# A change to a kernel

A Trainium2 kernel in Tile for eight cores. Each change is traced through the code before it is run; then its result is given, and at the end why.

## The inputs

From the reference program:

~~~python
kernel_name = 'mk_seq_preln_d1_jaxref_r8_90a8a0'
~~~

The reference program's inputs, by name, type and shape, before any split over the cores:

~~~text
L0_attn_hidden_states: bfloat16 [4, 512, 512]
L0_attn_Wq: bfloat16 [4096, 512]
L0_attn_Wk: bfloat16 [1024, 512]
L0_attn_Wv: bfloat16 [1024, 512]
L0_attn_Wo: bfloat16 [512, 4096]
L0_attn_Wg: bfloat16 [4096, 512]
L0_attn_Win: bfloat16 [32, 512]
L0_attn_dt_bias: bfloat16 [32]
L0_attn_A_log_bias: bfloat16 [32]
L0_attn_gnorm_w: bfloat16 [128]
L0_ffn_W: bfloat16 [512, 512]
L0_ffn_b: bfloat16 [512]
L0_ffn_Wq: bfloat16 [256, 512]
L0_ffn_Wk: bfloat16 [256, 512]
L0_ffn_A: bfloat16 [8, 16, 512]
L0_ffn_Bm: bfloat16 [8, 512, 16]
~~~

## The kernel

This version passes the check below.

~~~python
import numpy as np
import concourse.bass as bass
from concourse import mybir
from contextlib import ExitStack
F32 = mybir.dt.float32
BF = mybir.dt.bfloat16
FH = mybir.dt.float16
AF = mybir.ActivationFunctionType
OP = mybir.AluOpType
AX = mybir.AxisListType
GROUPS = [list(range(8))]
RANK = ("core_a", "core_b", "hbm")
NLE = "natural_log_exp_and_others"
def input_shard_spec():
    return {
        "L0_attn_hidden_states": (None, RANK, None),
        "L0_attn_Wq": (RANK, None),
        "L0_attn_Wk": (RANK, None),
        "L0_attn_Wv": (RANK, None),
        "L0_attn_Wg": (RANK, None),
        "L0_attn_Wo": (None, RANK),
        "L0_attn_Win": (RANK, None),
        "L0_attn_dt_bias": (RANK,),
        "L0_attn_A_log_bias": (RANK,),
        "L0_ffn_W": (RANK, None),
        "L0_ffn_Wq": (RANK, None),
        "L0_ffn_Wk": (RANK, None),
        "L0_ffn_A": (RANK, None, None),
        "L0_ffn_Bm": (RANK, None, None),
    }
def _bf16(a):
    import ml_dtypes
    return np.ascontiguousarray(a).astype(ml_dtypes.bfloat16)
def _tables():
    l = np.arange(512, dtype=np.float32)
    inv = (1.0 / 10000.0 ** (np.arange(0, 128, 2, dtype=np.float32) / 128)).astype(np.float32)
    ang = (inv[:, None] * l[None, :]).astype(np.float32)
    cos = np.concatenate([np.cos(ang), np.cos(ang)], 0)
    sin = np.concatenate([-np.sin(ang), np.sin(ang)], 0)
    rope = np.stack([cos, sin], 1).astype(np.float16)
    eye = np.eye(128, dtype=np.float32)
    one = np.ones((128, 128), np.float32)
    tri = np.triu(one)
    low = np.tril(one, -1)
    f32 = np.stack([eye, tri, low, one, -tri], 1)
    bft = _bf16(np.concatenate([eye, one / 128], 1))
    k = np.arange(64)
    j = np.arange(128)
    dl = np.ones((80, 256), np.float16)
    dl[:64, :128] = np.minimum(j, 64)[None, :] == k[:, None] + 1
    dl[:64, 128:] = j[None, :] - 64 == k[:, None]
    dr = np.zeros((80, 4, 128), np.float16)
    dr[:64, :, :64] = np.where(k[:, None] + 1 > k[None, :], -60000.0, 0.0)[:, None, :]
    dr[:64, :, 64:] = np.where(k[:, None] > k[None, :], -60000.0, 0.0)[:, None, :]
    for s in range(2):
        for h in range(4):
            dr[72 + s * 4 + h, h] = 1.0
    dtab = np.concatenate([dl, dr.reshape(80, 512)], 1)
    return rope, f32, bft, eye.astype(np.float16), dtab
def kernel(tc, ins, outs):
    nc = tc.nc
    ins = {k: v[tuple(slice(None) for _ in v.shape)] for k, v in ins.items()}
    E_ = mybir.EngineType
    with tc.manual_schedule(engines={E_.PE, E_.Activation, E_.DVE, E_.SP, E_.Pool}):
        _body(tc, nc, ins, outs[0])
def _body(tc, nc, ins, out):
    x = ins["L0_attn_hidden_states"]
    rope_np, f32_np, bft_np, eyeh_np, dt_np = _tables()
    rope_d = nc.inline_tensor(rope_np, name="ropetab")
    f_d = nc.inline_tensor(f32_np, name="f32tab")
    b_d = nc.inline_tensor(bft_np, name="bftab")
    h_d = nc.inline_tensor(eyeh_np, name="eyeh")
    d_d = nc.inline_tensor(dt_np, name="decaytab")
    def act(o, i, f, **kw):
        return nc.scalar.activation(out=o, in_=i, func=f, **kw)
    tt = nc.vector.tensor_tensor
    mm = nc.tensor.matmul
    NG = dict(skip_group_check=True)
    with ExitStack() as es:
        const = es.enter_context(tc.sbuf_pool(name="const", bufs=1))
        big = es.enter_context(tc.sbuf_pool(name="big", bufs=1))
        work = es.enter_context(tc.sbuf_pool(name="work", bufs=2))
        dram = es.enter_context(tc.tile_pool(name="dram", bufs=1, space=bass.MemoryType.DRAM))
        ps = es.enter_context(tc.psum_pool(name="ps", bufs=1))
        BANKS = {"A": 4, "py": 2, "pm": 2}
        def psum(tag, shape, dt=F32, name="pt"):
            return ps.tile(shape, dt, name=name, tag=tag, bufs=BANKS[tag])
        esA = ExitStack()
        pa = esA.enter_context(tc.sbuf_pool(name="phaseA", bufs=1))
        nc.scalar.preload_act_table_set(NLE)
        xo = [big.tile([128, 512], BF, name=f"xo{p}") for p in range(2)]
        for p in range(2):
            nc.sync.dma_start(out=xo[p][:], in_=x[2 * p : 2 * p + 2].rearrange("b q c -> (b q) c"))
        eyeh = const.tile([128, 128], FH, name="eyeh")
        nc.scalar.dma_start(out=eyeh[:], in_=h_d[:])
        ct = const.tile([128, 256], BF, name="ct")
        nc.sync.dma_start(out=ct[:], in_=b_d[:])
        ident = ct[:, 0:128]
        ones_m = ct[:, 128:256]
        wraw = big.tile([128, 16, 512], BF, name="wraw", tag="E")
        wq, wg, wkv = wraw[:, 0:4, :], wraw[:, 4:8, :], wraw[:, 12:14, :]
        win = pa.tile([4, 512], BF, name="win")
        nc.sync.dma_start(out=wkv[:, 0, :], in_=ins["L0_attn_Wk"])
        nc.sync.dma_start(out=wkv[:, 1, :], in_=ins["L0_attn_Wv"])
        nc.sync.dma_start(out=win[:], in_=ins["L0_attn_Win"])
        nc.sync.dma_start(out=wq, in_=ins["L0_attn_Wq"].rearrange("(t p) c -> p t c", p=128))
        cs = const.tile([128, 2, 512], FH, name="cs")
        nc.sync.dma_start(out=cs[:], in_=rope_d[:])
        sm = const.tile([128, 8], BF, name="sm")
        nc.gpsimd.dma_start(out=sm[:, 0:4], in_=ins["L0_attn_dt_bias"].unsqueeze(0).to_broadcast([128, 4]))
        nc.gpsimd.dma_start(out=sm[:, 4:8], in_=ins["L0_attn_A_log_bias"].unsqueeze(0).to_broadcast([128, 4]))
        gnb = const.tile([128, 1], BF, name="gnb")
        nc.gpsimd.dma_start(out=gnb[:], in_=ins["L0_attn_gnorm_w"].unsqueeze(1))
        ft = const.tile([128, 5, 128], F32, name="ft")
        LW = pa.tile([80, 16, 256], FH, name="LW")
        BD = pa.tile([80, 16, 512], FH, name="BD")
        fa = pa.tile([16, 512], BF, name="fa")
        fb = pa.tile([128, 4, 16], BF, name="fb")
        bias = const.tile([128, 512], BF, name="bias")
        def late_loads():
            q = nc.gpsimd
            wraw2 = pa.tile([128, 8, 512], BF, name="wraw2", tag="xv")
            wo, fl = wraw2[:, 0:4, :], wraw2[:, 4, :]
            q.dma_start(out=wo, in_=ins["L0_attn_Wo"].rearrange("(t p) c -> p t c", p=128))
            q.dma_start(out=fl[0:64], in_=ins["L0_ffn_W"])
            q.dma_start(out=fl[64:96], in_=ins["L0_ffn_Wq"])
            q.dma_start(out=fl[96:128], in_=ins["L0_ffn_Wk"])
            q.dma_start(out=fa[:], in_=ins["L0_ffn_A"].rearrange("e r c -> (e r) c"))
            q.dma_start(out=fb[:], in_=ins["L0_ffn_Bm"].rearrange("e (t p) r -> p (e t) r", p=128))
            q.dma_start(out=bias[:], in_=ins["L0_ffn_b"].unsqueeze(0).to_broadcast([128, 512]))
            return wo, fl
        eps = const.tile([128, 1], F32, name="eps")
        nc.vector.memset(eps[:], 1e-5)
        one1 = const.tile([128, 1], F32, name="one1")
        nc.vector.memset(one1[:], 1.0)
        def ln_stats(src):
            st = work.tile([128, 6], F32, name="st")
            mv = work.tile([128, 2], F32, name="mv")
            nc.vector.bn_stats(out=st[:], in_=src)
            nc.vector.bn_aggr(out=mv[:], in_=st[:])
            lv = work.tile([128, 1], F32, name="lv")
            act(lv[:], mv[:, 1:2], AF.Ln, bias=eps[:, 0:1])
            rs = work.tile([128, 1], F32, name="rs")
            act(rs[:], lv[:], AF.Exp, scale=-0.5)
            return mv, rs
        def ln_apply(src, dst, mv, rs):
            nc.vector.tensor_scalar(
                out=dst, in0=src, scalar1=mv[:, 0:1], scalar2=rs[:, 0:1], op0=OP.subtract, op1=OP.mult
            )
        xb = [big.tile([128, 8, 256], FH, name=f"xb{b}") for b in range(4)]
        lns = [ln_stats(xo[p][:]) for p in range(2)]
        snds = []
        def send_prep(p):
            xn = work.tile([128, 512], FH, name="xn")
            ln_apply(xo[p][:], xn[:], *lns[p])
            pt = psum("A", [128, 4, 128], FH, name="pxt")
            for kt in range(4):
                nc.tensor.transpose(out=pt[:, kt, :], in_=xn[:, kt * 128 : kt * 128 + 128], identity=eyeh[:])
            for b2 in range(2):
                snd = work.tile([128, 4, 64], FH, name="snd", bufs=4)
                nc.vector.tensor_copy(out=snd[:], in_=pt[:, :, 64 * b2 : 64 * b2 + 64])
                snds.append(snd)
        def bcasts(items):
            with tc.collective(
                replica_groups=GROUPS, shared_outs=[d for d, _, _ in items], sems=len(items)
            ) as cc:
                incs = [
                    cc.remote_dma_broadcast_einops(d, s_, remote_sem=sem, repeat=pat)
                    for (d, s_, pat), sem in zip(items, cc.sems)
                ]
                for (d, _, _), sem, inc in zip(items, cc.sems, incs):
                    cc.wait_inc(sem, inc, acquire=[d])
        send_prep(0)
        send_prep(1)
        bcasts([(xb[b][:], snds[b][:].rearrange("p k q -> p (k q)"), "R p f -> S p R f") for b in range(4)])
        nc.gpsimd.dma_start(out=ft[:], in_=f_d[:])
        nc.gpsimd.dma_start(out=LW[:], in_=d_d[:, 0:256].unsqueeze(1).to_broadcast([80, 16, 256]))
        nc.gpsimd.dma_start(out=BD[:], in_=d_d[:, 256:768].unsqueeze(1).to_broadcast([80, 16, 512]))
        nc.gpsimd.dma_start(out=wg, in_=ins["L0_attn_Wg"].rearrange("(t p) c -> p t c", p=128))
        def xT(b, kt):
            return xb[b][:, :, kt * 64 : kt * 64 + 64]
        wqT = big.tile([128, 4, 512], BF, name="wqT")
        wgT = big.tile([128, 4, 512], BF, name="wgT")
        wkT = big.tile([128, 4, 128], BF, name="wkT")
        wvT = big.tile([128, 4, 132], BF, name="wvT")
        woT = big.tile([128, 4, 512], BF, name="woT")
        gnw = const.tile([128, 1], F32, name="gnw")
        def tr4(srcs, n=128, rows=128):
            p = psum("A", [n, 4, rows], BF, name="pw")
            for j, s in enumerate(srcs):
                nc.tensor.transpose(out=p[:, j, :], in_=s, identity=ct[0:rows, 0:rows])
            return p
        def kts(s):
            return [s[:, kt * 128 : kt * 128 + 128] for kt in range(4)]
        nc.vector.tensor_copy(out=wkT[:], in_=tr4(kts(wkv[:, 0, :]))[:])
        nc.vector.tensor_copy(out=wvT[:, :, 0:128], in_=tr4(kts(wkv[:, 1, :]))[:])
        nc.vector.tensor_copy(out=wvT[:, :, 128:132], in_=tr4(kts(win[:]), rows=4)[:])
        def wq_tr(kt):
            p = tr4([wq[:, t, kt * 128 : kt * 128 + 128] for t in range(4)])
            d = wqT[:, kt, :].rearrange("p (a b) -> p a b", a=4)
            if kt % 2:
                nc.vector.tensor_copy(out=d, in_=p[:])
            else:
                nc.scalar.copy(out=d, in_=p[:])
        nc.vector.tensor_copy(out=gnw[:], in_=gnb[:])
        def wg_tr(kt):
            p = tr4([wg[:, t, kt * 128 : kt * 128 + 128] for t in range(4)])
            nc.scalar.copy(out=wgT[:, kt, :].rearrange("p (a b) -> p a b", a=4), in_=p[:])
        def wo_tr(h):
            p = tr4([wo[:, t, h * 128 : h * 128 + 128] for t in range(4)])
            act(woT[:, h, :].rearrange("p (a b) -> p a b", a=4), p[:], AF.Copy, scale=gnw[:, 0:1])
        fs = pa.tile([128, 4, 144], BF, name="fs")
        fbs = pa.tile([16, 512], BF, name="fbs")
        fwT = big.tile([128, 8, 576], BF, name="fwT")
        bmT = big.tile([128, 512], BF, name="bmT")
        def ffn_tr():
            nc.scalar.copy(out=fs[:, :, 0:128], in_=tr4(kts(fl))[:])
            nc.scalar.copy(out=fs[:, :, 128:144], in_=tr4(kts(fa[:]), rows=16)[:])
            nc.scalar.copy(
                out=fbs[:], in_=tr4([fb[:, t, :] for t in range(4)], n=16)[:].rearrange("p a b -> p (a b)")
            )
        qT = big.tile([128, 4, 4, 512], FH, name="qT")
        kT = big.tile([128, 4, 512], FH, name="kT")
        vsb = big.tile([128, 16, 128], BF, name="vsb")
        ktok = big.tile([128, 16, 128], FH, name="ktok")
        dz = const.tile([128, 16, 4], F32, name="dz")
        def mm4(p, lts, b):
            for kt in range(4):
                mm(p, lhsT=lts(kt), rhs=xT(b, kt), start=kt == 0, stop=kt == 3)
        def swap(raw, n):
            swp = pa.tile([128, 4, 512], FH, name="swp", bufs=2)
            nc.sync.dma_start(out=swp[0:64, 0:n], in_=raw[64:128, 0:n])
            nc.sync.dma_start(out=swp[64:128, 0:n], in_=raw[0:64, 0:n])
            return swp
        def rope(dst, raw, swp, n):
            tt(out=dst, in0=raw[:, 0:n], in1=cs[:, 0:1, :].to_broadcast([128, n, 512]), op=OP.mult)
            yield
            tt(out=swp[:, 0:n], in0=swp[:, 0:n], in1=cs[:, 1:2, :].to_broadcast([128, n, 512]), op=OP.mult)
            tt(out=dst, in0=dst, in1=swp[:, 0:n], op=OP.add)
            yield
        def k_proj(b, raw):
            p = psum("A", [128, 512], name="pk")
            mm4(p[:], lambda kt: wkT[:, kt, :], b)
            nc.scalar.copy(out=raw[:, b % 2, :], in_=p[:])
        def v_proj(b, xvf):
            for t2 in range(2):
                p = psum("A", [128, 2, 132], name="pv")
                for u in range(2):
                    t = 2 * t2 + u
                    for kt in range(4):
                        mm(
                            p[:, u, :], lhsT=xvf[:, kt, 128 * t : 128 * t + 128], rhs=wvT[:, kt, :],
                            start=kt == 0, stop=kt == 3,
                        )
                c = 4 * b + 2 * t2
                nc.vector.tensor_copy(out=dz[:, c : c + 2, :], in_=p[:, :, 128:132])
                nc.scalar.copy(out=vsb[:, c : c + 2, :], in_=p[:, :, 0:128])
        def k_tok(b):
            p = psum("A", [128, 4, 128], FH, name="pkt")
            for t in range(4):
                nc.tensor.transpose(out=p[:, t, :], in_=kT[:, b, t * 128 : t * 128 + 128], identity=eyeh[:])
            nc.vector.tensor_copy(out=ktok[:, 4 * b : 4 * b + 4, :], in_=p[:])
        ea = const.tile([128, 4], F32, name="ea")
        act(ea[:], sm[:, 4:8], AF.Exp)
        kropes = []
        for pr in range(2):
            raw = pa.tile([128, 4, 512], FH, name="raw", bufs=2)
            xvw = pa.tile([128, 2, 4, 512], FH, name="xv")
            for b in (2 * pr, 2 * pr + 1):
                nc.vector.tensor_copy(
                    out=xvw[:, b % 2].rearrange("p k (r q) -> p k r q", q=64),
                    in_=xb[b][:].rearrange("p r (k q) -> p k r q", q=64),
                )
                k_proj(b, raw)
                v_proj(b, xvw[:, b % 2])
                wq_tr(b)
            swp = swap(raw, 2)
            r = rope(kT[:, 2 * pr : 2 * pr + 2, :], raw, swp, 2)
            next(r)
            kropes.append(r)
        raws = {}
        def q_proj(b, hs):
            if b not in raws:
                raws[b] = pa.tile([128, 4, 512], FH, name="raw", bufs=2)
            for h in hs:
                p = psum("A", [128, 512], name="pq")
                mm4(p[:], lambda kt: wqT[:, kt, h * 128 : h * 128 + 128], b)
                nc.scalar.copy(out=raws[b][:, h, :], in_=p[:])
        gsd = dram.tile([2, 16, 4, 3, 128], FH, name="gsd")
        egd = dram.tile([16, 4, 128], FH, name="egd")
        eG = big.tile([128, 16, 512], FH, name="eG", tag="eG")
        wdec = const.tile([128, 16, 4], F32, name="wdec")
        dec = const.tile([128, 16, 4], F32, name="dec")
        def c64(name):
            return pa.tile([128, 16, 4], F32, name=name)
        def decays():
            z = c64("z")
            tt(out=z[:], in0=dz[:], in1=sm[:, 0:4].unsqueeze(1).to_broadcast([128, 16, 4]), op=OP.add)
            az = c64("az")
            nc.vector.scalar_tensor_tensor(out=az[:], in0=z[:], scalar=-1.0, in1=z[:], op0=OP.mult, op1=OP.min)
            ez = c64("ez")
            act(ez[:], az[:], AF.Exp)
            lz = c64("lz")
            act(lz[:], ez[:], AF.Ln, bias=one1[:, 0:1])
            yield
            dt = c64("dt")
            nc.vector.scalar_tensor_tensor(out=dt[:], in0=z[:], scalar=0.0, in1=lz[:], op0=OP.max, op1=OP.add)
            dtc = c64("dtc")
            nc.vector.tensor_scalar_max(out=dtc[:], in0=dt[:], scalar1=1e-19)
            l3 = pa.tile([128, 2, 64], F32, name="l3")
            act(l3[:], dtc[:].rearrange("p a b -> p (a b)").unsqueeze(1).to_broadcast([128, 2, 64]), AF.Ln)
            g = c64("g")
            nc.vector.scalar_tensor_tensor(
                out=g[:], in0=dt[:], scalar=-1.0, in1=ea[:].unsqueeze(1).to_broadcast([128, 16, 4]),
                op0=OP.mult, op1=OP.mult,
            )
            g3 = pa.tile([128, 2, 64], F32, name="g3")
            nc.vector.tensor_scalar_max(
                out=g3[:], in0=g[:].rearrange("p a b -> p (a b)").unsqueeze(1).to_broadcast([128, 2, 64]), scalar1=-200.0
            )
            yield
            g3f = g3[:].rearrange("p a b -> p (a b)")
            l3f = l3[:].rearrange("p a b -> p (a b)")
            pg = psum("pm", [128, 4, 128], name="pgt")
            pt = pg[:, 3, :].rearrange("p (w a b) -> p w a b", w=2, b=4)
            mm(pg[:, 0, :], lhsT=g3f, rhs=ft[:, 1, :], start=True, stop=True, **NG)
            mm(pg[:, 1, :], lhsT=g3f, rhs=ft[:, 4, :], start=False, stop=False, **NG)
            mm(pg[:, 1, :], lhsT=l3f, rhs=ft[:, 0, :], start=False, stop=True, **NG)
            mm(pg[:, 3, 0:64], lhsT=ft[:, 2, :], rhs=g3[:, 0, :], start=False, stop=True, **NG)
            mm(pg[:, 3, 64:128], lhsT=ft[:, 3, :], rhs=g3[:, 0, :], start=False, stop=True, **NG)
            gs = pa.tile([128, 3, 128], FH, name="gs")
            nc.vector.tensor_copy(out=gs[:, 0:2], in_=pg[:, 0:2, :])
            tt(out=gs[64:128, 0:2], in0=pg[64:128, 0:2, :], in1=gs[64:128, 0:2], op=OP.subtract)
            wd = c64("wd")
            tt(out=wd[:], in0=l3[:, 0, :].rearrange("p (a b) -> p a b", b=4), in1=pt[:, 0], op=OP.add)
            nc.vector.tensor_copy(out=gs[:, 2], in_=gs[:, 1])
            eg = pa.tile([64, 128], FH, name="eg")
            act(eg[:], pg[0:64, 0, :], AF.Exp)
            act(dec[:], pt[:, 1], AF.Exp)
            act(wdec[:], wd[:], AF.Exp)
            nc.sync.dma_start(
                out=gsd[:].rearrange("s c h w i -> (s c h) (w i)"), in_=gs[:].rearrange("p w i -> p (w i)")
            )
            nc.sync.dma_start(out=egd[:].rearrange("c h i -> (c h) i"), in_=eg[:])
            yield
        def decay_loads():
            for s in range(2):
                r = 72 + s * 4
                nc.sync.dma_start(
                    out=LW[r : r + 4], in_=gsd[s, :, :, 1:3, :].rearrange("c h w i -> h c (w i)")
                )
            for h in range(4):
                nc.sync.dma_start(
                    out=BD[64 + 2 * h : 66 + 2 * h, :, h * 128 : h * 128 + 128], in_=gsd[:, :, h, 0, :]
                )
        def load_eG(pr):
            nc.sync.dma_start(
                out=eG[:, 8 * pr : 8 * pr + 8, :].rearrange("p c f -> p (c f)"),
                in_=egd[8 * pr : 8 * pr + 8].rearrange("c h i -> (c h i)").unsqueeze(0).to_broadcast([128, 4096]),
            )
        S = big.tile([128, 4, 3, 512], BF, name="S")
        xss = {}
        def xs_scale(b):
            for n in range(3):
                c = 4 * b + n
                xs = pa.tile([128, 4, 128], BF, name="xs", bufs=4)
                for h in range(4):
                    eng = nc.vector if h < 2 else nc.gpsimd
                    eng.tensor_scalar_mul(out=xs[:, h, :], in0=vsb[:, c, :], scalar1=wdec[:, c, h : h + 1])
                xss[c] = xs
        def states(b, n):
            c = 4 * b + n
            pc = psum("pm", [128, 4, 128], name="pc")
            mm(pc[:], lhsT=ktok[:, c, :], rhs=xss.pop(c)[:], start=True, stop=True)
            if n == 0:
                nc.scalar.copy(out=S[:, b, 0, :], in_=pc[:].rearrange("p a b -> p (a b)"))
            else:
                for h in range(4):
                    hs = slice(h * 128, h * 128 + 128)
                    nc.vector.scalar_tensor_tensor(
                        out=S[:, b, n, hs], in0=S[:, b, n - 1, hs], scalar=dec[:, c, h : h + 1],
                        in1=pc[:, h, :], op0=OP.mult, op1=OP.add,
                    )
        wo, fl = late_loads()
        chain = decays()
        next(chain)
        q_proj(0, range(0, 2))
        next(chain)
        next(kropes[0])
        next(kropes[1])
        q_proj(0, range(2, 4))
        next(chain)
        swp0 = swap(raws[0], 4)
        k_tok(0)
        k_tok(1)
        q_proj(1, range(0, 2))
        xs_scale(0)
        decay_loads()
        r0 = rope(qT[:, 0], raws[0], swp0, 4)
        next(r0)
        k_tok(2)
        k_tok(3)
        q_proj(1, range(2, 4))
        swp1 = swap(raws[1], 4)
        load_eG(0)
        next(r0)
        E = big.tile([128, 16, 4, 128], BF, name="E", tag="E")
        def decay(c):
            pd = psum("A", [128, 4, 128], name="pd")
            for a in range(2):
                sl = slice(64 * a, 64 * a + 64)
                mm(
                    pd[:, :, sl], lhsT=LW[:, c, 128 * a : 128 * a + 128],
                    rhs=BD[:, c, :].rearrange("p (h i) -> p h i", h=4)[:, :, sl], start=True, stop=True, **NG,
                )
            act(E[:, c], pd[:], AF.Exp)
        for n in range(4):
            q_proj(2, [n])
            if n < 2:
                wg_tr(2 * n)
                wg_tr(2 * n + 1)
            if n < 3:
                states(0, n)
            if n >= 2:
                for m in range(3):
                    decay(3 * (n - 2) + m)
        swp2 = swap(raws[2], 4)
        load_eG(1)
        r1 = rope(qT[:, 1], raws[1], swp1, 4)
        next(r1)
        next(r1)
        xs_scale(1)
        r2 = rope(qT[:, 2], raws[2], swp2, 4)
        next(r2)
        for n in range(4):
            q_proj(3, [n])
            for m in range(3):
                if 6 + 3 * n + m < 16:
                    decay(6 + 3 * n + m)
            if n == 1:
                next(r2)
            if n >= 1:
                states(1, n - 1)
        swp3 = swap(raws[3], 4)
        xs_scale(2)
        r3 = rope(qT[:, 3], raws[3], swp3, 4)
        gate = big.tile([128, 4, 4, 512], BF, name="gate")
        def scores(c):
            b, tk = c // 4, slice(c % 4 * 128, c % 4 * 128 + 128)
            psc = psum("pm", [128, 4, 128], name="psc")
            mm(psc[:], lhsT=kT[:, b, tk], rhs=qT[:, b, :, tk], start=True, stop=True)
            tt(out=E[:, c], in0=psc[:], in1=E[:, c], op=OP.mult)
            if c % 4:
                e = eG[:, c, :].rearrange("p (h i) -> p h i", h=4)
                nc.gpsimd.tensor_tensor(out=e, in0=qT[:, b, :, tk], in1=e, op=OP.mult)
        def gate_unit(u):
            b, h = u // 4, u % 4
            p = psum("A", [128, 512], name="pg")
            mm4(p[:], lambda kt: wgT[:, kt, h * 128 : h * 128 + 128], b)
            act(gate[:, b, h, :], p[:], AF.Silu)
            scores(u)
        def chunk_a(c):
            b, n = c // 4, c % 4
            py = psum("py", [128, 4, 128], name="py")
            mm(py[:], lhsT=vsb[:, c, :], rhs=E[:, c], start=True, stop=True, **NG)
            if n > 0:
                for h in range(4):
                    hs = slice(h * 128, h * 128 + 128)
                    mm(py[:, h, :], lhsT=S[:, b, n - 1, hs], rhs=eG[:, c, hs], start=False, stop=True, **NG)
            act(E[:, c], py[:], AF.Square)
            g = gate[:, b, :, n * 128 : n * 128 + 128]
            tt(out=g, in0=py[:], in1=g, op=OP.mult)
        rss, y2s, parts = {}, {}, {}
        def rstd(b):
            nc.scalar.preload_act_table_set(NLE)
            ms = psum("pm", [128, 16], name="ms")
            for n in range(4):
                for h in range(4):
                    m = 4 * n + h
                    mm(ms[:, m : m + 1], lhsT=E[:, 4 * b + n, h, :], rhs=ones_m[:, 0:1], start=True, stop=True, **NG)
            lr = work.tile([128, 16], F32, name="lr")
            act(lr[:], ms[:], AF.Ln, bias=eps[:, 0:1])
            rss[b] = work.tile([128, 16], BF, name="rss")
            act(rss[b][:], lr[:], AF.Exp, scale=-0.5)
        def chunk_c(c):
            b, n = c // 4, c % 4
            if n == 0:
                y2s[b] = pb.tile([128, 4, 4, 128], BF, name="y2")
            pr_ = psum("pm", [128, 4, 128], name="prr")
            for h in range(4):
                m = 4 * n + h
                mm(
                    pr_[:, h, :], lhsT=rss[b][:, m : m + 1].to_broadcast([128, 128]), rhs=ident,
                    start=True, stop=True, **NG,
                )
            g = gate[:, b, :, n * 128 : n * 128 + 128]
            y2 = y2s[b]
            for a in range(2):
                w16 = slice(16 * (2 * n + a), 16 * (2 * n + a) + 16)
                tt(
                    out=y2[:, :, :, w16],
                    in0=g[:, :, 64 * a : 64 * a + 64].rearrange("p h (t u) -> p h t u", u=16),
                    in1=pr_[:, :, 64 * a : 64 * a + 64].rearrange("p h (t u) -> p h t u", u=16),
                    op=OP.mult,
                )
        def wo_piece(b, t):
            nt = 2 if b == 3 else 4
            if t % nt == 0:
                parts[b] = pb.tile([128, nt, 512], BF, name="part", tag=f"part{nt}")
            po = psum("A", [128, 512], name="po")
            for h in range(4):
                mm(po[:], lhsT=y2s[b][:, h, t, :], rhs=woT[:, h, :], start=h == 0, stop=h == 3)
            nc.scalar.copy(out=parts[b][:, t % nt, :], in_=po[:])
            if t % nt == nt - 1:
                reduce_rows(b, parts[b], t + 1 - nt)
        alls = []
        red = [big.tile([128, 512], BF, name=f"red{p}") for p in range(2)]
        def reduce_rows(b, part, t0):
            r0 = 64 * (b % 2) + 16 * t0
            dst = red[b // 2][r0 : r0 + 16 * part.shape[1], :]
            with tc.collective(replica_groups=GROUPS, shared_outs=[dst], shared_ins=[part[:]], sems=1) as cc:
                (s,) = cc.sems
                inc = cc.remote_dma_broadcast_einops(
                    dst, part[:], remote_sem=s, reduce="R (S p) t c -> S (t p) c", op=OP.add
                )
                cc.wait_inc(s, inc, acquire=[dst], acquire_for_writing=[part[:]])
        yos = {}
        def ffn(pr):
            x2 = pb.tile([128, 512], F32, name="x2", bufs=2)
            tt(out=x2[:], in0=xo[pr][:], in1=red[pr][:], op=OP.add)
            mv, rs = ln_stats(x2[:])
            yield
            xn = pb.tile([128, 512], FH, name="xnf", bufs=2)
            ln_apply(x2[:], xn[:], mv, rs)
            pt_ = psum("A", [128, 4, 128], FH, name="pft")
            for kt in range(4):
                nc.tensor.transpose(out=pt_[:, kt, :], in_=xn[:, kt * 128 : kt * 128 + 128], identity=eyeh[:])
            xT_ = pb.tile([128, 4, 128], FH, name="xTf", bufs=2)
            nc.vector.tensor_copy(out=xT_[:], in_=pt_[:])
            tt(out=x2[:], in0=x2[:], in1=bias[:], op=OP.add)
            yield
            pqk = psum("A", [128, 8, 64], name="pqk")
            ph = psum("A", [128, 8, 16], name="ph")
            pw_ = psum("A", [128, 512], name="pwf")
            for kt in range(4):
                o = kt * 144
                mm(pqk[:], lhsT=xT_[:, kt, :], rhs=fwT[:, :, o + 64 : o + 128], start=kt == 0, stop=kt == 3)
            for kt in range(4):
                o = kt * 144
                mm(ph[:], lhsT=xT_[:, kt, :], rhs=fwT[:, :, o + 128 : o + 144], start=kt == 0, stop=kt == 3)
            for kt in range(4):
                o = kt * 144
                mm(pw_[:], lhsT=xT_[:, kt, :], rhs=fwT[:, :, o : o + 64], start=kt == 0, stop=False)
            ksb = pb.tile([128, 8, 32], F32, name="ksb", bufs=2)
            act(ksb[:], pqk[:, :, 32:64], AF.Copy)
            pr_ = pb.tile([128, 8, 32], F32, name="prod", bufs=2)
            tt(out=pr_[:], in0=pqk[:, :, 0:32], in1=ksb[:], op=OP.mult)
            sc = work.tile([128, 8], F32, name="scf")
            nc.vector.tensor_reduce(out=sc[:], in_=pr_[:], axis=AX.X, op=OP.add)
            mx = work.tile([128, 1], F32, name="mx")
            nc.vector.tensor_reduce(out=mx[:], in_=sc[:], axis=AX.X, op=OP.max)
            sc2 = work.tile([128, 8], F32, name="sc2")
            nc.vector.tensor_scalar(out=sc2[:], in0=sc[:], scalar1=mx[:, 0:1], scalar2=None, op0=OP.subtract)
            ex = work.tile([128, 8], F32, name="ex")
            sm_ = work.tile([128, 1], F32, name="smx")
            act(ex[:], sc2[:], AF.Exp, scale=float(1.0 / np.sqrt(32.0)), accum_out=sm_[:])
            yield
            rv = work.tile([128, 1], F32, name="rv")
            nc.vector.reciprocal(out=rv[:], in_=sm_[:])
            hw = pb.tile([128, 8, 16], BF, name="hw", bufs=2)
            nc.vector.scalar_tensor_tensor(
                out=hw[:], in0=ph[:], scalar=rv[:, 0:1], in1=ex[:].unsqueeze(2).to_broadcast([128, 8, 16]),
                op0=OP.mult, op1=OP.mult,
            )
            pht = psum("A", [128, 128], BF, name="pht")
            nc.tensor.transpose(out=pht[:], in_=hw[:].rearrange("p a b -> p (a b)"), identity=ident)
            hT = pb.tile([128, 128], BF, name="hT", bufs=2)
            nc.vector.tensor_copy(out=hT[:], in_=pht[:])
            yield
            mm(pw_[:], lhsT=hT[:], rhs=bmT[:], start=False, stop=True)
            yo = pb.tile([128, 512], BF, name="yo", bufs=2)
            tt(out=yo[:], in0=pw_[:], in1=x2[:], op=OP.add)
            yos[pr] = yo
            yield
        def gather(pr):
            al, yo = alls[0][:, pr], yos[pr]
            if pr == 0:
                bcasts([(al, yo[:], "R q c -> S q R c")])
            else:
                bcasts([(al[64 * a : 64 * a + 64], yo[64 * a : 64 * a + 64], "R q c -> S q R c") for a in range(2)])
            for b2 in range(2):
                nc.sync.dma_start(
                    out=out[2 * pr + b2].rearrange("(r q) c -> q r c", q=64), in_=al[64 * b2 : 64 * b2 + 64],
                )
        f0 = ffn(0)
        for u in range(29):
            if u < 16:
                gate_unit(u)
            if u in (8, 12, 16):
                rstd(u // 4 - 2)
                if u < 16:
                    nc.scalar.preload_act_table_set("silu_and_others")
            if 4 <= u < 20:
                chunk_a(u - 4)
            if u == 0 or u == 2:
                next(r3)
            if u == 1:
                ffn_tr()
            if 2 <= u < 5:
                states(2, u - 2)
            elif 6 <= u < 9:
                states(3, u - 6)
            if u == 5:
                xs_scale(3)
            if 3 <= u < 7:
                wo_tr(u - 3)
            if u == 7:
                bcasts(
                    [
                        (fwT[:], fs[:].rearrange("p a b -> p (a b)"), "R p f -> S p R f"),
                        (bmT[:], fbs[:], "R p f -> S (R p) f"),
                    ]
                )
            if u == 8:
                esA.close()
                pb = es.enter_context(tc.sbuf_pool(name="phaseB", bufs=2, reuse_waits="tile"))
            if 9 <= u < 21:
                chunk_c(u - 9)
            elif u in (21, 22):
                chunk_c(2 * u - 30)
                chunk_c(2 * u - 29)
            if 13 <= u:
                wo_piece((u - 13) // 4, (u - 13) % 4)
            if u == 20:
                rstd(3)
                alls.append(big.tile([128, 2, 8, 512], BF, name="alls", tag="eG"))
            if u == 27:
                next(f0)
        f1 = ffn(1)
        for _ in range(3):
            next(f0)
        next(f1)
        next(f0)
        gather(0)
        for _ in range(4):
            next(f1)
        gather(1)
~~~

## The check

Each version is built for the chip and then run in the instruction-level simulator with its race detector on. The run must end, and the outputs must be finite and agree with the reference within bounds. A version can fail by a data race, a semaphore race, a deadlock, NaN or inf, wrong values, a read of memory that it has not written, or a refusal by the build. The simulator fills memory that was never written with NaN and refuses most reads of bytes that still belong to an earlier tile. Tile gives a tile its slot at its first write; tiles of one tag take their slots in the order in which the code first writes them, while other ready work may be reordered; a deadlock over slots is found when the kernel is built. The race detector takes semaphore waits and drains, with what follows from them, as order. Queue order serves between TensorE's matmuls and transposes, except in the row-tile case below; on another engine it does not order a compute instruction's write after an earlier compute instruction's read, whatever the distance. It also counts as data races, when nothing orders them, two engines on one PSUM bank and 32-partition quadrant, reads included; two matmuls from different row tiles of one tiling mode into one bank and quadrant; and two Pool instructions in which different Q7 cores both read or both write the same 16 partitions, the cores being counted from each operand's start partition. A wait on an engine's compute instruction covers its earlier compute instructions. Most reads of SBUF or PSUM bytes last written under another tensor's name are refused, padding included.

## Change 1, to the kernel above

~~~diff
--- before.py
+++ after.py
@@ -43,7 +43,9 @@
     tri = np.triu(one)
     low = np.tril(one, -1)
     f32 = np.stack([eye, tri, low, one, -tri], 1)
-    bft = _bf16(np.concatenate([eye, one / 128], 1))
+    sel = np.tile(np.tile(np.eye(16, dtype=np.float32), (8, 1))[:, None, None, :], (1, 4, 4, 1))
+    sel *= np.eye(4, dtype=np.float32)[None, :, :, None]
+    bft = _bf16(np.concatenate([eye, one / 128, sel.reshape(128, 256)], 1))
     k = np.arange(64)
     j = np.arange(128)
     dl = np.ones((80, 256), np.float16)
@@ -93,10 +95,11 @@
             nc.sync.dma_start(out=xo[p][:], in_=x[2 * p : 2 * p + 2].rearrange("b q c -> (b q) c"))
         eyeh = const.tile([128, 128], FH, name="eyeh")
         nc.scalar.dma_start(out=eyeh[:], in_=h_d[:])
-        ct = const.tile([128, 256], BF, name="ct")
+        ct = const.tile([128, 512], BF, name="ct")
         nc.sync.dma_start(out=ct[:], in_=b_d[:])
         ident = ct[:, 0:128]
         ones_m = ct[:, 128:256]
+        sel = ct[:, 256:512].rearrange("p (t q) -> p t q", t=4)
         wraw = big.tile([128, 16, 512], BF, name="wraw", tag="E")
         wq, wg, wkv = wraw[:, 0:4, :], wraw[:, 4:8, :], wraw[:, 12:14, :]
         win = pa.tile([4, 512], BF, name="win")
@@ -116,7 +119,7 @@
         BD = pa.tile([80, 16, 512], FH, name="BD")
         fa = pa.tile([16, 512], BF, name="fa")
         fb = pa.tile([128, 4, 16], BF, name="fb")
-        bias = const.tile([128, 512], BF, name="bias")
+        biasr = const.tile([1, 512], BF, name="biasr")
         def late_loads():
             q = nc.gpsimd
             wraw2 = pa.tile([128, 8, 512], BF, name="wraw2", tag="xv")
@@ -127,20 +130,20 @@
             q.dma_start(out=fl[96:128], in_=ins["L0_ffn_Wk"])
             q.dma_start(out=fa[:], in_=ins["L0_ffn_A"].rearrange("e r c -> (e r) c"))
             q.dma_start(out=fb[:], in_=ins["L0_ffn_Bm"].rearrange("e (t p) r -> p (e t) r", p=128))
-            q.dma_start(out=bias[:], in_=ins["L0_ffn_b"].unsqueeze(0).to_broadcast([128, 512]))
+            q.dma_start(out=biasr[:], in_=ins["L0_ffn_b"].unsqueeze(0))
             return wo, fl
         eps = const.tile([128, 1], F32, name="eps")
         nc.vector.memset(eps[:], 1e-5)
         one1 = const.tile([128, 1], F32, name="one1")
         nc.vector.memset(one1[:], 1.0)
-        def ln_stats(src):
-            st = work.tile([128, 6], F32, name="st")
-            mv = work.tile([128, 2], F32, name="mv")
+        def ln_stats(src, n=128):
+            st = work.tile([n, 6], F32, name="st")
+            mv = work.tile([n, 2], F32, name="mv")
             nc.vector.bn_stats(out=st[:], in_=src)
             nc.vector.bn_aggr(out=mv[:], in_=st[:])
-            lv = work.tile([128, 1], F32, name="lv")
-            act(lv[:], mv[:, 1:2], AF.Ln, bias=eps[:, 0:1])
-            rs = work.tile([128, 1], F32, name="rs")
+            lv = work.tile([n, 1], F32, name="lv")
+            act(lv[:], mv[:, 1:2], AF.Ln, bias=eps[0:n, 0:1])
+            rs = work.tile([n, 1], F32, name="rs")
             act(rs[:], lv[:], AF.Exp, scale=-0.5)
             return mv, rs
         def ln_apply(src, dst, mv, rs):
@@ -185,6 +188,8 @@
         wvT = big.tile([128, 4, 132], BF, name="wvT")
         woT = big.tile([128, 4, 512], BF, name="woT")
         gnw = const.tile([128, 1], F32, name="gnw")
+        one_r = const.tile([1, 128], BF, name="one_r")
+        nc.vector.memset(one_r[:], 1.0)
         def tr4(srcs, n=128, rows=128):
             p = psum("A", [n, 4, rows], BF, name="pw")
             for j, s in enumerate(srcs):
@@ -471,26 +476,22 @@
             g = gate[:, b, :, n * 128 : n * 128 + 128]
             tt(out=g, in0=py[:], in1=g, op=OP.mult)
         rss, y2s, parts = {}, {}, {}
-        def rstd(b):
-            nc.scalar.preload_act_table_set(NLE)
-            ms = psum("pm", [128, 16], name="ms")
-            for n in range(4):
-                for h in range(4):
-                    m = 4 * n + h
-                    mm(ms[:, m : m + 1], lhsT=E[:, 4 * b + n, h, :], rhs=ones_m[:, 0:1], start=True, stop=True, **NG)
-            lr = work.tile([128, 16], F32, name="lr")
-            act(lr[:], ms[:], AF.Ln, bias=eps[:, 0:1])
-            rss[b] = work.tile([128, 16], BF, name="rss")
-            act(rss[b][:], lr[:], AF.Exp, scale=-0.5)
+        def rstd(c):
+            ms = psum("pm", [128, 4], name="ms")
+            for h in range(4):
+                mm(ms[:, h : h + 1], lhsT=E[:, c, h, :], rhs=ones_m[:, 0:1], start=True, stop=True, **NG)
+            me = work.tile([128, 4], F32, name="me")
+            nc.vector.tensor_scalar_add(out=me[:], in0=ms[:], scalar1=1e-5)
+            rss[c] = work.tile([128, 4], BF, name="rss", bufs=5)
+            nc.gpsimd.tensor_scalar(out=rss[c][:], in0=me[:], scalar1=-0.5, scalar2=None, op0=OP.pow)
         def chunk_c(c):
             b, n = c // 4, c % 4
             if n == 0:
                 y2s[b] = pb.tile([128, 4, 4, 128], BF, name="y2")
             pr_ = psum("pm", [128, 4, 128], name="prr")
             for h in range(4):
-                m = 4 * n + h
                 mm(
-                    pr_[:, h, :], lhsT=rss[b][:, m : m + 1].to_broadcast([128, 128]), rhs=ident,
+                    pr_[:, h, :], lhsT=rss[c][:, h : h + 1].to_broadcast([128, 128]), rhs=ident,
                     start=True, stop=True, **NG,
                 )
             g = gate[:, b, :, n * 128 : n * 128 + 128]
@@ -503,7 +504,7 @@
                     in1=pr_[:, :, 64 * a : 64 * a + 64].rearrange("p h (t u) -> p h t u", u=16),
                     op=OP.mult,
                 )
-        def wo_piece(b, t):
+        def wo_piece(b, t, done):
             nt = 2 if b == 3 else 4
             if t % nt == 0:
                 parts[b] = pb.tile([128, nt, 512], BF, name="part", tag=f"part{nt}")
@@ -512,94 +513,116 @@
                 mm(po[:], lhsT=y2s[b][:, h, t, :], rhs=woT[:, h, :], start=h == 0, stop=h == 3)
             nc.scalar.copy(out=parts[b][:, t % nt, :], in_=po[:])
             if t % nt == nt - 1:
-                reduce_rows(b, parts[b], t + 1 - nt)
-        alls = []
-        red = [big.tile([128, 512], BF, name=f"red{p}") for p in range(2)]
+                done(b, parts[b], t + 1 - nt)
+        red = big.tile([128, 512], BF, name="red")
         def reduce_rows(b, part, t0):
-            r0 = 64 * (b % 2) + 16 * t0
-            dst = red[b // 2][r0 : r0 + 16 * part.shape[1], :]
-            with tc.collective(replica_groups=GROUPS, shared_outs=[dst], shared_ins=[part[:]], sems=1) as cc:
-                (s,) = cc.sems
-                inc = cc.remote_dma_broadcast_einops(
-                    dst, part[:], remote_sem=s, reduce="R (S p) t c -> S (t p) c", op=OP.add
-                )
+            dst = red[64 * b : 64 * b + 64, :]
+            ctx = ExitStack()
+            cc = ctx.enter_context(
+                tc.collective(replica_groups=GROUPS, shared_outs=[dst], shared_ins=[part[:]], sems=1)
+            )
+            (s,) = cc.sems
+            inc = cc.remote_dma_broadcast_einops(
+                dst, part[:], remote_sem=s, reduce="R (S p) t c -> S (t p) c", op=OP.add
+            )
+            def finish():
                 cc.wait_inc(s, inc, acquire=[dst], acquire_for_writing=[part[:]])
-        yos = {}
-        def ffn(pr):
-            x2 = pb.tile([128, 512], F32, name="x2", bufs=2)
-            tt(out=x2[:], in0=xo[pr][:], in1=red[pr][:], op=OP.add)
-            mv, rs = ln_stats(x2[:])
-            yield
-            xn = pb.tile([128, 512], FH, name="xnf", bufs=2)
-            ln_apply(x2[:], xn[:], mv, rs)
-            pt_ = psum("A", [128, 4, 128], FH, name="pft")
+                ctx.close()
+            pending.append(finish)
+        pending = []
+        def ffn(n, T, addends, dst):
+            p2, p1 = T
+            pft = psum(p1, [128, 4, n], FH, name="pft")
+            px = psum(p2, [n, 512], name="px")
+            pqk = psum(p1, [n, 2, 8, 32], name="pqk")
+            ph = psum(p2, [n, 8, 16], name="ph")
+            for i, (lt, rh) in enumerate(addends):
+                mm(px[:], lhsT=lt, rhs=rh, start=i == 0, stop=False, **NG)
+            mv, rs = ln_stats(px[:], n)
+            xn = pb.tile([n, 512], FH, name="xnf")
+            ln_apply(px[:], xn[:], mv, rs)
+            yield
             for kt in range(4):
-                nc.tensor.transpose(out=pt_[:, kt, :], in_=xn[:, kt * 128 : kt * 128 + 128], identity=eyeh[:])
-            xT_ = pb.tile([128, 4, 128], FH, name="xTf", bufs=2)
-            nc.vector.tensor_copy(out=xT_[:], in_=pt_[:])
-            tt(out=x2[:], in0=x2[:], in1=bias[:], op=OP.add)
-            yield
-            pqk = psum("A", [128, 8, 64], name="pqk")
-            ph = psum("A", [128, 8, 16], name="ph")
-            pw_ = psum("A", [128, 512], name="pwf")
-            for kt in range(4):
-                o = kt * 144
-                mm(pqk[:], lhsT=xT_[:, kt, :], rhs=fwT[:, :, o + 64 : o + 128], start=kt == 0, stop=kt == 3)
+                nc.tensor.transpose(out=pft[:, kt, :], in_=xn[:, kt * 128 : kt * 128 + 128], identity=eyeh[0:n, 0:n])
+            xT_ = pb.tile([128, 4, n], FH, name="xTf")
+            nc.vector.tensor_copy(out=xT_[:], in_=pft[:])
+            yield
+            for qk in (1, 0):
+                for kt in range(4):
+                    o = kt * 144 + 64 + 32 * qk
+                    mm(pqk[:, qk], lhsT=xT_[:, kt, :], rhs=fwT[:, :, o : o + 32], start=qk == 1 and kt == 0, stop=kt == 3, **NG)
+                if qk:
+                    ksb = pb.tile([n, 8, 32], F32, name="ksb")
+                    nc.scalar.copy(out=ksb[:], in_=pqk[:, 1])
+            pr_ = pb.tile([n, 8, 32], F32, name="prod")
+            nc.vector.scalar_tensor_tensor(
+                out=pr_[:], in0=pqk[:, 0], scalar=float(1.0 / np.sqrt(32.0)), in1=ksb[:], op0=OP.mult, op1=OP.mult
+            )
             for kt in range(4):
                 o = kt * 144
                 mm(ph[:], lhsT=xT_[:, kt, :], rhs=fwT[:, :, o + 128 : o + 144], start=kt == 0, stop=kt == 3)
+            mm(px[:], lhsT=one_r[0:1, 0:n], rhs=biasr[:], start=False, stop=False, **NG)
             for kt in range(4):
                 o = kt * 144
-                mm(pw_[:], lhsT=xT_[:, kt, :], rhs=fwT[:, :, o : o + 64], start=kt == 0, stop=False)
-            ksb = pb.tile([128, 8, 32], F32, name="ksb", bufs=2)
-            act(ksb[:], pqk[:, :, 32:64], AF.Copy)
-            pr_ = pb.tile([128, 8, 32], F32, name="prod", bufs=2)
-            tt(out=pr_[:], in0=pqk[:, :, 0:32], in1=ksb[:], op=OP.mult)
-            sc = work.tile([128, 8], F32, name="scf")
+                mm(px[:], lhsT=xT_[:, kt, :], rhs=fwT[:, :, o : o + 64], start=False, stop=False, **NG)
+            sc = work.tile([n, 8], F32, name="scf")
             nc.vector.tensor_reduce(out=sc[:], in_=pr_[:], axis=AX.X, op=OP.add)
-            mx = work.tile([128, 1], F32, name="mx")
-            nc.vector.tensor_reduce(out=mx[:], in_=sc[:], axis=AX.X, op=OP.max)
-            sc2 = work.tile([128, 8], F32, name="sc2")
-            nc.vector.tensor_scalar(out=sc2[:], in0=sc[:], scalar1=mx[:, 0:1], scalar2=None, op0=OP.subtract)
-            ex = work.tile([128, 8], F32, name="ex")
-            sm_ = work.tile([128, 1], F32, name="smx")
-            act(ex[:], sc2[:], AF.Exp, scale=float(1.0 / np.sqrt(32.0)), accum_out=sm_[:])
-            yield
-            rv = work.tile([128, 1], F32, name="rv")
+            mx = work.tile([n, 1], F32, name="mx")
+            nc.vector.tensor_reduce(out=mx[:], in_=sc[:], axis=AX.X, op=OP.max, negate=True)
+            ex = work.tile([n, 8], F32, name="ex")
+            sm_ = work.tile([n, 1], F32, name="smx")
+            act(ex[:], sc[:], AF.Exp, bias=mx[:, 0:1], accum_out=sm_[:])
+            yield
+            rv = work.tile([n, 1], F32, name="rv")
             nc.vector.reciprocal(out=rv[:], in_=sm_[:])
-            hw = pb.tile([128, 8, 16], BF, name="hw", bufs=2)
+            hw = pb.tile([n, 8, 16], BF, name="hw")
             nc.vector.scalar_tensor_tensor(
-                out=hw[:], in0=ph[:], scalar=rv[:, 0:1], in1=ex[:].unsqueeze(2).to_broadcast([128, 8, 16]),
+                out=hw[:], in0=ph[:], scalar=rv[:, 0:1], in1=ex[:].unsqueeze(2).to_broadcast([n, 8, 16]),
                 op0=OP.mult, op1=OP.mult,
             )
-            pht = psum("A", [128, 128], BF, name="pht")
-            nc.tensor.transpose(out=pht[:], in_=hw[:].rearrange("p a b -> p (a b)"), identity=ident)
-            hT = pb.tile([128, 128], BF, name="hT", bufs=2)
+            pht = psum(p1, [128, n], BF, name="pht")
+            nc.tensor.transpose(out=pht[:], in_=hw[:].rearrange("p a b -> p (a b)"), identity=ct[0:n, 0:n])
+            hT = pb.tile([128, n], BF, name="hT")
             nc.vector.tensor_copy(out=hT[:], in_=pht[:])
             yield
-            mm(pw_[:], lhsT=hT[:], rhs=bmT[:], start=False, stop=True)
-            yo = pb.tile([128, 512], BF, name="yo", bufs=2)
-            tt(out=yo[:], in0=pw_[:], in1=x2[:], op=OP.add)
-            yos[pr] = yo
-            yield
-        def gather(pr):
-            al, yo = alls[0][:, pr], yos[pr]
-            if pr == 0:
-                bcasts([(al, yo[:], "R q c -> S q R c")])
-            else:
-                bcasts([(al[64 * a : 64 * a + 64], yo[64 * a : 64 * a + 64], "R q c -> S q R c") for a in range(2)])
-            for b2 in range(2):
+            mm(px[:], lhsT=hT[:], rhs=bmT[:], start=False, stop=True, **NG)
+            yo = pb.tile([n, 512], BF, name="yo")
+            nc.scalar.copy(out=yo[:], in_=px[:])
+            yos[dst] = yo
+            yield
+        yos = {}
+        def residual(b):
+            r = slice(64 * (b % 2), 64 * (b % 2) + 64)
+            return ident[r, r], xo[b // 2][r, :]
+        def run(g, k):
+            for _ in range(k):
+                next(g)
+        def a2a(b, part, t0):
+            cc, sem = tail
+            d = rx[b][:, t0 : t0 + part.shape[1], :]
+            i = b - 2 + t0 // 2
+            incs[i] = cc.remote_dma_broadcast_einops(
+                d.rearrange("p t c -> p (t c)"), part[:].rearrange("p t c -> p (t c)"), remote_sem=sem[i],
+                rearrange="R (S p) f -> S (R p) f",
+            )
+        def arrive(b, t0, nt):
+            cc, sem = tail
+            i = b - 2 + t0 // 2
+            cc.wait_inc(sem[i], incs[i], acquire=[rx[b][:, t0 : t0 + nt, :]])
+        def gather(b, i):
+            cc, sem = tail
+            al = alls[:, 0] if b == 0 else alls[64 * (b - 2) : 64 * (b - 2) + 64, 1]
+            inc = cc.remote_dma_broadcast_einops(al, yos[b][:], remote_sem=sem[i], repeat="R q c -> S q R c")
+            cc.wait_inc(sem[i], inc, acquire=[al])
+            for b2 in range(2 if b == 0 else 1):
                 nc.sync.dma_start(
-                    out=out[2 * pr + b2].rearrange("(r q) c -> q r c", q=64), in_=al[64 * b2 : 64 * b2 + 64],
-                )
-        f0 = ffn(0)
-        for u in range(29):
+                    out=out[b + b2].rearrange("(r q) c -> q r c", q=64), in_=al[64 * b2 : 64 * b2 + 64],
+                )
+        rx, incs = {}, {}
+        esT = ExitStack()
+        for u in range(26):
             if u < 16:
                 gate_unit(u)
-            if u in (8, 12, 16):
-                rstd(u // 4 - 2)
-                if u < 16:
-                    nc.scalar.preload_act_table_set("silu_and_others")
             if 4 <= u < 20:
                 chunk_a(u - 4)
             if u == 0 or u == 2:
@@ -624,24 +647,46 @@
             if u == 8:
                 esA.close()
                 pb = es.enter_context(tc.sbuf_pool(name="phaseB", bufs=2, reuse_waits="tile"))
-            if 9 <= u < 21:
-                chunk_c(u - 9)
-            elif u in (21, 22):
-                chunk_c(2 * u - 30)
-                chunk_c(2 * u - 29)
-            if 13 <= u:
-                wo_piece((u - 13) // 4, (u - 13) % 4)
+            if u == 18:
+                nc.scalar.preload_act_table_set(NLE)
             if u == 20:
-                rstd(3)
-                alls.append(big.tile([128, 2, 8, 512], BF, name="alls", tag="eG"))
-            if u == 27:
-                next(f0)
-        f1 = ffn(1)
-        for _ in range(3):
-            next(f0)
-        next(f1)
-        next(f0)
-        gather(0)
-        for _ in range(4):
-            next(f1)
-        gather(1)
+                alls = big.tile([128, 2, 8, 512], BF, name="alls", tag="eG")
+                for b in (2, 3):
+                    rx[b] = pb.tile([128, 4, 512], BF, name=f"rx{b}", bufs=1)
+            if u in (17, 21):
+                pending.pop()()
+            if u == 21:
+                cc = esT.enter_context(
+                    tc.collective(
+                        replica_groups=GROUPS, shared_outs=[rx[2][:], rx[3][:], alls[:]], sems=6,
+                    )
+                )
+                tail = cc, cc.sems
+            if 5 <= u < 21:
+                rstd(u - 5)
+            if 9 <= u < 22:
+                chunk_c(u - 6)
+            if u == 8:
+                for c in range(3):
+                    chunk_c(c)
+            if 10 <= u:
+                wo_piece((u - 10) // 4, (u - 10) % 4, reduce_rows if u < 18 else a2a)
+            if u == 23:
+                f0 = ffn(128, ("py", "pm"), [(ident, red[:]), (ident, xo[0][:])], 0)
+                run(f0, 1)
+            if u == 25:
+                run(f0, 1)
+        f2 = ffn(64, ("A", "A"), [(residual(2))] + [(sel[:, t, :], rx[2][:, t, :]) for t in range(4)], 2)
+        f3 = ffn(64, ("py", "pm"), [(residual(3))] + [(sel[:, t, :], rx[3][:, t, :]) for t in range(4)], 3)
+        arrive(2, 0, 4)
+        run(f0, 1)
+        run(f2, 2)
+        run(f0, 2)
+        arrive(3, 0, 2)
+        arrive(3, 2, 2)
+        gather(0, 3)
+        run(f2, 3)
+        gather(2, 4)
+        run(f3, 5)
+        gather(3, 5)
+        esT.close()
~~~

### Trace

1. The diff, hunk by hunk.
- `_tables` adds `sel`, so `bft` becomes [128, 512]; `ct` widens to match.
- `bias` [128,512] becomes `biasr` [1,512]. `one_r` is new.
- `ln_stats` takes `n`.
- `rstd` goes per chunk: `ms` [128,4] in tag `pm`, `me`, and `rss` with `bufs=5`, using a Pool `pow`.
- `red` becomes one tile. `reduce_rows` leaves its collective open and queues `finish`.
- `ffn` is rewritten with PSUM tags by argument, and `px` holds residual, bias and result.
- `a2a`, `arrive` and `gather` use one tail collective with six semaphores, plus `rx[2]`, `rx[3]` and `alls`.
- The loop shrinks to 26 trips and the tail is reordered.

2. Does `sel` add up the right rows? `np.eye(16)` tiled by 8 gives [p, q'] = (p%16 == q'). With `eye(4)`, `sel[p,t,16t'+q']` is 1 when t = t' and p%16 = q'. In `a2a`, `"R (S p) f -> S (R p) f"` splits 128 partitions as 8·16, so receiver row 16R+p holds rank R's partial sum. The product `sel[:,t,:]`ᵀ · `rx[b][:,t,:]` therefore sums over R into row 16t+p. The `y2` layout puts token 128n+64a+16t+u at column 16(2n+a)+u of slot t, so rank S=2n+a owns row 16t+u. `residual(b)` adds `xo` in the same row order. The sums agree.

3. The loop indices. `rstd(u-5)` gives c=0 at u=5 and c=15 at u=20; `chunk_a(u-4)` wrote those squares a trip earlier. At u=8, `rstd(3)` precedes `chunk_c` 0, 1, 2; at u=9 come `rstd(4)` and `chunk_c(3)`. At most four `rss` tiles wait at once, against five slots. `chunk_c(15)` is at u=21. `wo_piece(0,0)` at u=10 needs chunks 0 to 3, finished at u=9; `wo_piece(3,0)` at u=22 needs chunk 15, done at 21. `y2s[2]` is first written at u=14, after block 0's last `wo_piece` at u=13; `y2s[3]` at 18, after 17. `pb` opens at u=8 before its first `chunk_c`, and `states(3, 2)` precedes `esA.close()`.

4. Do the collectives overlap wrongly? Block 0 opens at u=13. At u=17 `pending.pop()()` runs before `wo_piece(1,3)` opens block 1. Block 1 finishes at u=21, and only then is the tail opened, ahead of `wo_piece(2,3)`, which needs `tail`. Tail indices: block 2 gives i=0; block 3 gives 1 (t0=0, u=23) and 2 (t0=2, u=25); gathers use 3, 4, 5. Six distinct semaphores, each with one send and one `wait_inc`. The slot of `part4` block 0 is rewritten at u=18, after `acquire_for_writing` at 17.

5. Are `red`, `rx` and `alls` filled before they are read? `f0` starts at u=23, after `finish` for both halves of `red`. `arrive(2,0,4)` precedes `run(f2, 2)`; both arrivals of block 3 precede `run(f3, 5)`. `alls` takes the `eG` slot, whose last reader is `chunk_a(15)` at u=19; both are 16 KiB per partition. `rx` lies in space freed by `phaseA`, claimed through `shared_outs` with `reuse_waits="tile"`. How that claim signals peers is not shown.

6. PSUM in `ffn`. `px` starts with `start=i == 0`, which clears the bank's bits; later matmuls add. VectorE reads it mid-group in `ln_stats(px[:], n)`. The Trainium skill's PSUM page allows a synchronised read of a partial sum inside a group, and Tile serializes two engines on one bank within a tensor, so the bias matmul follows `ln_apply`. `pqk` is 512 fp32, one bank: the k half runs first with the only `start=True`, and the q half overwrites because its columns' bits were cleared and not set again. Can `ksb`'s ScalarE read collide with the q matmuls? The same bank serialization orders them.

7. Row tiles. `residual(3)` contracts partitions 64–127 into `px` partitions 0–63, followed by K=128 matmuls and one K=1 bias matmul. Are two of these different row tiles of one tiling mode? The row sizes are 64, 128 and 32, so the modes differ; each short mode appears once in that bank. `residual(2)` sits at row 0 in another tag. No pair matches the race rule.

8. PSUM slots. `f0`: `px` and `ph` in `py` (two banks); `pft`, `pqk`, `pht` in `pm`, each released as the next is needed. The last `py` of `chunk_a` is at u=19 and the last `prr` at u=21. `f2` holds four `A` banks (`px`, `pft`, `pqk`, `ph`); `pht` reuses `pft`'s, already copied to `xT_`. `f3` starts after `f0` has ended. Generator steps: `f0` 1+1+1+2, `f2` 2+3, `f3` 5, each five yields. No cycle appears.

9. Operands. `nc.gpsimd.tensor_scalar` with `OP.pow` reads `me`, in SBUF, not PSUM, since `me` was moved there by VectorE. The Trainium skill does not say whether Pool takes `pow`; nothing printed refuses it. (ms+1e-5)^-0.5 equals the old Ln/Exp form. `negate=True` only shifts the softmax. The 1/√32 factor moved into `pr_`. `one_r` is memset before use, `biasr` loaded in `late_loads`. The transposes for n=64 use 64×64 identities.

10. `yo` now has three tiles for two slots: `f3`'s `yo` takes `f0`'s slot, read by `gather(0, 3)`. Does anything order that read before the ScalarE write? `wait_inc` with `acquire=[al]` concerns arrivals, not this core's own source reads. The source is a local tile, though, and the remote DMA is an access that Tile's release of the slot depends on; Tile generates those waits for each accessor. The DMA was issued in program order before `run(f3, 5)`, so waiting for it cannot deadlock.

11. Activation tables. The last Silu is at u=15; NLE is preloaded at u=18, before the Ln of `f0`. `Square` was used after an NLE preload in the earlier code's trips 16 to 19 as well, and a missing set would be loaded.

12. Space. `phaseB` loses `x2` (4 KiB) and gains `rx` (8 KiB), coming to about 39 KiB in the area that LW, BD, `xv`, `raw` and `swp` (48 KiB) vacated. Small growth; no sum needed.

13. Weighing. No fault follows from the printed lines. The riskiest access is the third `yo` write over a gather's source, closed by Tile's release over all accessors of the slot; next is Pool `pow`, on which the Trainium skill is silent. The forecast is a pass, with the remaining doubt on those two and on the long-open collectives.

Verdict before the run: it passes the check (chance of passing: 76 in 100).

### Result

The version was refused by the build.

~~~text
AssertionError: tensor_scalar on nc.gpsimd: op0=pow and op1=bypass must each be one of bypass, add, subtract, mult, max, min, is_equal, is_gt, is_ge, is_le, is_lt, the Pool engine's TENSOR_SCALAR op set (neuron-cc: NCC_IXCG966 "Instruction engine check failed (Pool)"; a bit-vector op pair is a Vector-engine-only form there, NCC_IBIR766). not_equal and the bit-vector ops run on nc.vector.tensor_scalar; divide, pow, mod and abs_max on neither engine's tensor_scalar
~~~

## Trying a fix

The message refuses a `tensor_scalar` on `nc.gpsimd` with `op0=pow` and `op1=bypass`. `bypass` is in the Pool set and `pow` is not. The only such line is the one the change put into `rstd(c)`, with `scalar1=-0.5, scalar2=None, op0=OP.pow`. It is first traced at u=5, from `rstd(u - 5)`. The message adds that neither engine's `tensor_scalar` takes `pow`, so moving the line to `nc.vector` would be refused too. The other printed Pool arithmetic uses `mult` only. A repair must supply (ms+1e-5)^-0.5 per chunk by accepted operations. `Ln` with bias `eps`, then `Exp` with scale -0.5, is the kernel's earlier form. Both need the NLE tables while Silu runs until u=15, so the preload returns. The per-chunk split, the five `rss` slots and the tail stay.

~~~diff
--- before.py
+++ after.py
@@ -481,8 +481,9 @@
             for h in range(4):
                 mm(ms[:, h : h + 1], lhsT=E[:, c, h, :], rhs=ones_m[:, 0:1], start=True, stop=True, **NG)
-            me = work.tile([128, 4], F32, name="me")
-            nc.vector.tensor_scalar_add(out=me[:], in0=ms[:], scalar1=1e-5)
+            nc.scalar.preload_act_table_set(NLE)
+            lr = work.tile([128, 4], F32, name="lr")
+            act(lr[:], ms[:], AF.Ln, bias=eps[:, 0:1])
             rss[c] = work.tile([128, 4], BF, name="rss", bufs=5)
-            nc.gpsimd.tensor_scalar(out=rss[c][:], in0=me[:], scalar1=-0.5, scalar2=None, op0=OP.pow)
+            act(rss[c][:], lr[:], AF.Exp, scale=-0.5)
         def chunk_c(c):
             b, n = c // 4, c % 4
~~~

No `pow` remains, and exp(-0.5·ln(ms+eps)) is the same value. `lr` has the size of `me`, so space does not grow. ScalarE now releases the `ms` bank, after the Square that its matmuls need anyway, so no slot cycle appears. Silu follows NLE without a preload, as it already does at u=0. The build stopped inside the loop, so the rewritten `ffn`, `negate=True` and the tail collective are untested; they carry most of the doubt. Chance of passing: 58 in 100.

The patched version passed the check.

The run confirms that with `pow` gone the build accepts the program and the check passes; the patched version was not run on a chip. The patch cures the refused form. It gives up the Pool path of `rstd`: ScalarE does `Ln` and `Exp` for each of 16 chunks, and for c=0 to 9 a Silu follows, so the tables alternate. The preload kept at u=18 repeats the one of `rstd(12)` at u=17.

## Why change 1 failed

The rule that decides is a builder rule, and the message is its source: each op of a Pool `tensor_scalar` must belong to that instruction's op set, whatever the memory of its operands. Moving `ms` into SBUF as `me` answers only the separate ban on PSUM. Before the change, `rstd` did its arithmetic on ScalarE with `AF.Ln` and `AF.Exp`, so no Pool op set applied to it.

On a chip. The build refuses this version, so no program exists and nothing reaches a chip.

The trace in hindsight. Step 9 reached the right line and then let it go with "nothing printed refuses it". The absence of a printed refusal was counted as permission. Step 13 then ranked it second among the risks and kept a forecast of a pass.

The diff itself gave grounds for doubt. The printed Pool arithmetic of the passing kernel is `tensor_scalar_mul` and a `tensor_tensor` with `OP.mult`, and nothing printed there uses `OP.pow` on any engine.

Step 4's "Block 1 finishes at u=21" holds for the place of the call in the code, not for the arrival of the count. Here `wait_inc` itself only declares a count; later writes of `part[:]` and later accesses of `dst` are among what waits for it. The slot order still closes, and the patched version, which leaves these collectives as they were, passed.

To carry over. When a change moves arithmetic to a Pool `tensor_scalar` with a new op, check both ops of the pair against the set that Pool accepts for that instruction form; an operand in SBUF does not make an op such as pow legal. By the message, pow is refused in a `tensor_scalar` on `nc.vector` as well.
